# A change to a kernel

A Trainium2 kernel in Tile for eight cores. Each change is traced through the code before it is run; then its result is given, and at the end why.

## The inputs

From the reference program:

~~~python
kernel_name = 'mk_flamingo_gated_d1_seqx_r4_0c01fd'
~~~

The reference program's inputs, by name, type and shape, before any split over the cores:

~~~text
x: bfloat16 [16, 128, 256]
ctx_1024: bfloat16 [16, 128, 256]
g_xattn: bfloat16 [1]
g_ffn: bfloat16 [1]
L0_xattn_igate_w: bfloat16 [8, 768]
L0_xattn_igate_b: bfloat16 [8]
L0_xattn_fgate_w: bfloat16 [8, 768]
L0_xattn_fgate_b: bfloat16 [8]
L0_xattn_norm_w: bfloat16 [256]
L0_ffn_rw1: bfloat16 [256, 1024]
L0_ffn_rb1: bfloat16 [1024]
L0_ffn_rw2: bfloat16 [1024, 8]
L0_ffn_rb2: bfloat16 [8]
L0_ffn_ew1: bfloat16 [8, 256, 1024]
L0_ffn_eb1: bfloat16 [8, 1024]
L0_ffn_ew2: bfloat16 [8, 1024, 256]
L0_ffn_eb2: bfloat16 [8, 256]
~~~

## The kernel

This version passes the check below.

~~~python
import contextlib
import concourse.bass as bass
from concourse import mybir
from concourse.kernels.custom_comms.operand import get_peer_info
from concourse.libnrt import PhysicalAddress, logical_to_physical_core_id
F32 = mybir.dt.float32
BF16 = mybir.dt.bfloat16
F16 = mybir.dt.float16
I32 = mybir.dt.int32
U32 = mybir.dt.uint32
ALU = mybir.AluOpType
ACTF = mybir.ActivationFunctionType
AX = mybir.AxisListType
ENG = mybir.EngineType
CORES = ("core_a", "core_b", "hbm")
P = 128
NS = 520
ST = 104
NST = NS // ST
CAP = 1024.0
G = 40
def input_shard_spec():
    return {
        "x": (CORES, None, None),
        "ctx_1024": (CORES, None, None),
    }
def core(arm, logical):
    return PhysicalAddress.from_phys(logical_to_physical_core_id(logical, arm.node_id_4), node_id=arm.node_id_4)
def kernel(tc, ins, outs):
    nc = tc.nc
    out = outs[0]
    pid = nc.vector.partition_id()
    with (
        tc.sbuf_pool(name="const", bufs=1) as cp,
        tc.sbuf_pool(name="work", bufs=1) as wp,
        tc.sbuf_pool(name="hbuf", bufs=3) as hp,
        tc.psum_pool(name="psA", bufs=4) as pA,
        contextlib.ExitStack() as stack,
        tc.manual_schedule(engines={ENG.PE, ENG.Activation, ENG.DVE, ENG.Pool}),
    ):
        def bank(shape, dt=F32, name="pa"):
            return pA.tile(shape, dt, tag="a", name=name)
        xs = wp.tile([P, 2, 256], BF16, name="xs")
        cs = wp.tile([P, 2, 256], BF16, name="cs")
        nc.sync.dma_start(out=xs[:], in_=ins["x"].rearrange("b s c -> s b c"))
        nc.scalar.dma_start(out=cs[:], in_=ins["ctx_1024"].rearrange("b s c -> s b c"))
        gw = wp.tile([8, 2, 768], BF16, name="gw")
        nc.sync.dma_start(out=gw[:, 0, :], in_=ins["L0_xattn_igate_w"][:, :])
        nc.scalar.dma_start(out=gw[:, 1, :], in_=ins["L0_xattn_fgate_w"][:, :])
        brow = wp.tile([1, 160], BF16, name="brow")
        nc.vector.memset(brow[:], 0.0)
        wz = cp.tile([P, 512], BF16, name="wz")
        nc.vector.memset(wz[:], 0.0)
        ones = cp.tile([P, 256], BF16, name="ones")
        nc.vector.memset(ones[:], 1.0)
        nc.sync.dma_start(out=brow[0:1, 32:40], in_=ins["L0_xattn_igate_b"][:].unsqueeze(0))
        nc.scalar.dma_start(out=brow[0:1, 96:104], in_=ins["L0_xattn_fgate_b"][:].unsqueeze(0))
        nc.scalar.preload_act_table_set("natural_log_exp_and_others")
        eps = cp.tile([P, 1], F32, name="eps")
        nc.vector.memset(eps[:], 1e-5)
        one1 = cp.tile([P, 1], F32, name="one1")
        nc.vector.memset(one1[:], 1.0)
        epb = cp.tile([P, 1], F32, name="epb")
        nc.vector.memset(epb[:], 1e-6 * 1e-5 ** 0.5)
        onesf = cp.tile([P, P], F32, name="onesf")
        nc.vector.memset(onesf[:], 1.0)
        wT = wp.tile([P, 6, 160], BF16, name="wT")
        nc.vector.memset(wT[:], 0.0)
        ahl = wp.tile([P, P], BF16, name="ahl")
        nc.vector.memset(ahl[:], 0.0)
        mhl = wp.tile([P, P], BF16, name="mhl")
        nc.vector.memset(mhl[:], 0.0)
        rw1 = wp.tile([P, 2, 1024], BF16, name="rw1")
        nwg = wp.tile([P, 258], BF16, name="nwg")
        brows = wp.tile([P, P], BF16, name="brows")
        nc.vector.memset(brows[64:P, :], 0.0)
        rb2 = wp.tile([1, 8], BF16, name="rb2")
        rw2 = wp.tile([P, 8, 8], BF16, name="rw2")
        eb2 = wp.tile([8, 256], BF16, name="eb2")
        w1 = [wp.tile([P, 2, 1024], BF16, name=f"w1_{e}") for e in range(8)]
        w2 = [wp.tile([P, 8, 256], BF16, name=f"w2_{e}") for e in range(8)]
        def load_w(e):
            nc.sync.dma_start(out=w1[e][:], in_=ins["L0_ffn_ew1"][e].rearrange("(k p) h -> p k h", p=P))
            nc.sync.dma_start(out=w2[e][:], in_=ins["L0_ffn_ew2"][e].rearrange("(k p) c -> p k c", p=P))
        nc.sync.dma_start(out=rw1[:], in_=ins["L0_ffn_rw1"].rearrange("(k p) h -> p k h", p=P))
        nc.sync.dma_start(out=nwg[:, 256:257], in_=ins["g_xattn"][:].partition_broadcast(P))
        nc.sync.dma_start(out=nwg[:, 257:258], in_=ins["g_ffn"][:].partition_broadcast(P))
        nc.sync.dma_start(out=nwg[:, 0:256], in_=ins["L0_xattn_norm_w"][:].partition_broadcast(P))
        nc.sync.dma_start(out=brows[64:72, :], in_=ins["L0_ffn_rb1"][:].rearrange("(k p) -> k p", p=P))
        nc.sync.dma_start(out=brows[0:64, :], in_=ins["L0_ffn_eb1"].rearrange("e (k p) -> (e k) p", p=P))
        nc.sync.dma_start(out=rw2[:], in_=ins["L0_ffn_rw2"].rearrange("(k p) e -> p k e", p=P))
        load_w(0)
        nc.sync.dma_start(out=rb2[:], in_=ins["L0_ffn_rb2"][:].unsqueeze(0))
        nc.sync.dma_start(out=eb2[:], in_=ins["L0_ffn_eb2"][:, :])
        for e in range(1, 8):
            load_w(e)
        call = wp.tile([8, 8], BF16, name="call")
        every = [wp.tile([P, 8, 256], BF16, name=f"every{b}") for b in range(2)]
        cc = stack.enter_context(
            tc.collective(replica_groups=[list(range(8))], shared_outs=[call[:], every[0][:], every[1][:]], sems=3)
        )
        d0 = cp.tile([P, P], F32, name="d0")
        nc.gpsimd.iota(d0[:], [[1, P]], base=0, channel_multiplier=-1, allow_small_or_imprecise_dtypes=True)
        ident = cp.tile([P, P], BF16, name="ident")
        nc.vector.tensor_scalar(ident[:], d0[:], 0.0, None, ALU.is_equal)
        selv = cp.tile([P, 16], F32, name="selv")
        nc.gpsimd.iota(selv[:], [[-32, 2], [-1, 8]], base=0, channel_multiplier=1, allow_small_or_imprecise_dtypes=True)
        sel0 = cp.tile([P, 16], F32, name="sel0")
        nc.gpsimd.tensor_scalar(sel0[:], selv[:], 0.0, None, ALU.is_equal)
        sels = cp.tile([P, 16], F32, name="sels")
        nc.gpsimd.tensor_scalar(sels[:], selv[:], 64.0, None, ALU.is_equal)
        nc.gpsimd.tensor_tensor(sels[:], sels[:], sel0[:], ALU.add)
        sel = cp.tile([P, 16, P], BF16, name="sel")
        nc.gpsimd.tensor_copy(out=sel[:], in_=sels[:].unsqueeze(2).broadcast_to([P, 16, P]))
        sel5 = sel[:].rearrange("p (b c j) s -> p b c j s", b=2, c=2)
        vau = wp.tile([P, 2, 8, 33], BF16, name="vau")
        nc.gpsimd.memset(vau[:, :, :, 32:33], 1.0)
        vs = wp.tile([P, 2, 8], F32, name="vs")
        iota8 = cp.tile([P, 8], F32, name="iota8")
        nc.gpsimd.iota(iota8[:], [[1, 8]], base=0, channel_multiplier=0, allow_small_or_imprecise_dtypes=True)
        iota1 = cp.tile([P, 256], F16, name="iota1")
        nc.gpsimd.iota(iota1[:], [[1, 256]], base=1, channel_multiplier=0, allow_small_or_imprecise_dtypes=True)
        iotas = cp.tile([P, NS], F16, name="iotas")
        nc.gpsimd.iota(iotas[:], [[1, NS]], base=0, channel_multiplier=0, allow_small_or_imprecise_dtypes=True)
        tri = cp.tile([8, 8], F32, name="tri")
        nc.gpsimd.iota(tri[:], [[1, 8]], base=0, channel_multiplier=-1, allow_small_or_imprecise_dtypes=True)
        nc.gpsimd.tensor_scalar(tri[:], tri[:], 0.0, None, ALU.is_gt)
        trb = cp.tile([8, P], BF16, name="trb")
        slot = cp.tile([P, NST], F32, name="slot")
        nc.gpsimd.iota(slot[:], [[ST, NST]], base=0, channel_multiplier=1, allow_small_or_imprecise_dtypes=True)
        slot7 = cp.tile([P, 2], F32, name="slot7")
        nc.gpsimd.iota(slot7[:], [[P, 2]], base=0, channel_multiplier=1, allow_small_or_imprecise_dtypes=True)
        identf = cp.tile([P, P], F32, name="identf")
        nc.gpsimd.tensor_scalar(identf[:], d0[:], 0.0, None, ALU.is_equal)
        upper = cp.tile([P, P], BF16, name="upper")
        nc.gpsimd.tensor_scalar(upper[:], d0[:], 0.0, None, ALU.is_gt)
        mask = cp.tile([P, P], BF16, name="mask")
        st = {}
        def ln_stats(src, b, nm):
            if nm not in st:
                st[nm] = (
                    wp.tile([P, 2, 6], F32, name=f"st{nm}"),
                    wp.tile([P, 2, 2], F32, name=f"mv{nm}"),
                    wp.tile([P, 2], F32, name=f"rs{nm}"),
                )
            s_, mv, _ = st[nm]
            nc.vector.bn_stats(out=s_[:, b, :], in_=src[:, b, :])
            nc.vector.bn_aggr(out=mv[:, b, :], in_=s_[:, b, :])
        def ln_rstd(nm, bs=slice(0, 2)):
            _, mv, rs = st[nm]
            nc.scalar.activation(rs[:, bs], mv[:, bs, 1], ACTF.Ln, bias=eps[:])
            nc.scalar.activation(rs[:, bs], rs[:, bs], ACTF.Exp, scale=-0.5)
        def ln_apply(src, dst, b, nm, eng):
            _, mv, rs = st[nm]
            eng.tensor_scalar(dst[:, b, :], src[:, b, :], mv[:, b, 0:1], rs[:, b:b + 1], ALU.subtract, ALU.mult)
        with tc.psum_pool(name="psE", bufs=3) as pE, tc.psum_pool(name="psW", bufs=1) as pW:
            def small(shape, dt=F32, name="pe"):
                return pE.tile(shape, dt, tag="e", name=name)
            pwm = pW.tile([P, 512], F32, name="pwm")
            gates_ = []
            def warm(n, gate=None):
                for _ in range(n):
                    if gate is None:
                        nc.tensor.matmul(pwm[:], wz[:, 0:P], wz[:], start=True, stop=True)
                    else:
                        nc.tensor.matmul(pwm[0:1, :], gate[:], wz[:], start=True, stop=True)
            def gate():
                t = wp.tile([P, 1], BF16, name=f"gt{len(gates_)}")
                gates_.append(t)
                nc.vector.memset(t[:], 0.0)
                return t
            def tp(src, b, name):
                pt = small([P, 2, P], BF16, name=name)
                for c in range(2):
                    nc.tensor.transpose(pt[:, c, :], src[:, b, c * P:(c + 1) * P], ident[:])
                return pt
            cT = wp.tile([P, 2, 256], BF16, name="cT")
            qT = wp.tile([P, 2, 256], BF16, name="qT")
            q = wp.tile([P, 2, 256], BF16, name="q")
            xT = wp.tile([P, 2, 256], BF16, name="xT")
            warm(5)
            for b in range(2):
                ln_stats(xs, b, "1")
            ln_rstd("1")
            nc.vector.tensor_scalar(mask[:], d0[:], 0.0, -30000.0, ALU.is_lt, ALU.mult)
            for b in range(2):
                pt = tp(cs, b, "ptc")
                nc.vector.tensor_copy(out=cT[:, :, b * P:(b + 1) * P], in_=pt[:])
            pw = small([P, 6, 2, 8], BF16, name="pw")
            for j in range(6):
                for i in range(2):
                    nc.tensor.transpose(pw[:, j, i, :], gw[:, i, j * P:(j + 1) * P], ident[0:8, 0:8])
            nc.scalar.copy(wT[:, :, 32:160].rearrange("p j (g x) -> p j g x", x=64)[:, :, :, 0:8], pw[:])
            warm(3)
            pls = []
            def mask_mm():
                pl = bank([P, 2, 2, P], name="pl")
                nc.tensor.matmul(
                    pl[:].rearrange("p b c s -> p (b c) s"), ident[:],
                    mask[:].unsqueeze(1).broadcast_to([P, 4, P]), start=True, stop=False, skip_group_check=True,
                )
                pls.append(pl)
            mask_mm()
            for b in range(2):
                ln_apply(xs, q, b, "1", nc.vector)
            for b in range(2):
                pt = tp(q, b, "ptq")
                if b:
                    nc.scalar.copy(qT[:, :, b * P:(b + 1) * P], pt[:])
                else:
                    nc.vector.tensor_copy(out=qT[:, :, b * P:(b + 1) * P], in_=pt[:])
            for b in range(2):
                c3 = cs[:, b, :].rearrange("p (h d) -> p h d", d=32)
                nc.vector.tensor_reduce(vs[:, b, :], c3, AX.X, ALU.add)
            vw = wp.tile([P, 2, 8, 32], BF16, name="vw")
            nwt3 = nwg[:, 0:256].rearrange("p (h d) -> p h d", d=32)
            for b in range(2):
                c3 = cs[:, b, :].rearrange("p (h d) -> p h d", d=32)
                nc.vector.scalar_tensor_tensor(
                    vau[:, b, :, 0:32], vs[:, b, :].unsqueeze(2).broadcast_to([P, 8, 32]), -1.0 / 32, c3, ALU.mult, ALU.add
                )
                nc.gpsimd.tensor_tensor(vw[:, b], vau[:, b, :, 0:32], nwt3, ALU.mult)
            pg = small([P, P], name="pg")
            lst = [(brow[0:1, 32:160], ones[0:1, 0:P]), (brow[0:1, 0:P], ones[0:1, 0:P])]
            for j in (2, 3, 4, 5, 0, 1):
                for b in range(2):
                    lo = 32 - 32 * b
                    src = qT if j < 2 else cT
                    lst.append((wT[:, j, lo:lo + P], src[:, j % 2, b * P:(b + 1) * P]))
            for i, (l, r) in enumerate(lst):
                nc.tensor.matmul(pg[:], l, r, start=(i == 0), stop=(i == len(lst) - 1))
            fz = wp.tile([G, P], F32, name="fz")
            ab = wp.tile([G, P], F32, name="ab")
            ig = wp.tile([G, P], F32, name="ig")
            nc.scalar.activation(ab[:], pg[64:64 + G, :], ACTF.Abs)
            nc.scalar.activation(ab[:], ab[:], ACTF.Exp, scale=-1.0)
            nc.scalar.activation(ab[:], ab[:], ACTF.Ln, bias=one1[0:G, :])
            nc.vector.tensor_scalar(fz[:], pg[64:64 + G, :], 0.0, None, ALU.min)
            nc.vector.tensor_copy(out=ig[:], in_=pg[0:G, :])
            qk = []
            for j in range(4):
                pq = small([P, 2, 2, P], name="pq")
                for b in range(2):
                    for c in range(2):
                        nc.tensor.matmul(
                            pq[:, b, c, :],
                            cT[32 * j:32 * j + 32, c, b * P:(b + 1) * P],
                            qT[32 * j:32 * j + 32, c, b * P:(b + 1) * P],
                            start=True, stop=True,
                        )
                qs = wp.tile([P, 512], BF16, name=f"qk{j}")
                nc.scalar.activation(
                    qs[:], pq[:].rearrange("p b c s -> p (b c s)"), ACTF.Copy, scale=32.0 ** -0.5
                )
                qk.append(qs)
                if j < 3:
                    mask_mm()
            pb_ = small([P, 72], BF16, name="pbias")
            nc.tensor.transpose(pb_[:], brows[0:72, :], ident[0:72, 0:72])
            bcol = wp.tile([P, 72], F32, name="bcol")
            tg = wp.tile([P, 2], F32, name="tg")
            nc.scalar.activation(tg[:], nwg[:, 256:258], ACTF.Exp, scale=-2.0)
            lf = wp.tile([G, P], F32, name="lf")
            nc.vector.tensor_tensor(lf[:], fz[:], ab[:], ALU.subtract)
            F = wp.tile([G, P], F32, name="F")
            nc.vector.tensor_tensor_scan(F[:], onesf[0:G, :], lf[:], 0.0, ALU.mult, ALU.add)
            a = wp.tile([G, P], F32, name="a")
            nc.vector.tensor_tensor(a[:], ig[:], F[:], ALU.subtract)
            M = wp.tile([G, P], F32, name="M")
            nc.vector.tensor_tensor_scan(M[:], a[:], a[:], -3.0e38, ALU.max, ALU.max)
            nc.gpsimd.tensor_copy(out=ahl[0:G, :], in_=a[:])
            nc.gpsimd.tensor_tensor(ahl[64:64 + G, :], a[:], ahl[0:G, :], ALU.subtract)
            nc.vector.tensor_scalar(mhl[0:G, :], M[:], -1.0, None, ALU.mult)
            nc.vector.scalar_tensor_tensor(mhl[64:64 + G, :], M[:], -1.0, mhl[0:G, :], ALU.mult, ALU.subtract)
            mxd = wp.tile([G, P], F32, name="mxd")
            nc.vector.tensor_tensor(mxd[:], F[:], M[:], ALU.add)
            nc.vector.tensor_copy(out=bcol[:], in_=pb_[:])
            nc.gpsimd.tensor_scalar(tg[:], tg[:], 1.0, None, ALU.add)
            nc.vector.reciprocal(tg[:], tg[:])
            nc.gpsimd.tensor_scalar(tg[:], tg[:], 2.0, -1.0, ALU.mult, ALU.add)
            nc.vector.tensor_copy(out=trb[:], in_=tri[:, bass.ds(pid, 1)].broadcast_to([8, P]))
            for b in range(2):
                nc.gpsimd.memset(every[b][:], 0.0)
            eT7 = wp.tile([P, 2, 256], BF16, name="eT7")
            nc.gpsimd.memset(eT7[:], 0.0)
            eS = []
            for i in range(3):
                eS.append(wp.tile([P, 2, 256], BF16, name=f"eS{i}"))
                nc.gpsimd.memset(eS[i][:], 0.0)
            base = wp.tile([P, 9], F32, name="base")
            nc.gpsimd.memset(base[:, 0:1], 0.0)
            CT = []
            D = []
            for j in range(4):
                nc.tensor.matmul(pls[j][:], ahl[:], sel5[:, :, :, j, :], start=False, stop=False, skip_group_check=True)
                for b in range(2):
                    for c in range(2):
                        nc.tensor.matmul(
                            pls[j][:, b, c, :], sel5[:, b, c, j, :], mhl[:], start=False, stop=True, skip_group_check=True
                        )
                d = wp.tile([P, 512], BF16, name=f"D{j}")
                nc.scalar.activation(d[:], pls[j][:].rearrange("p b c s -> p (b c s)"), ACTF.Exp)
                D.append(d)
            for j in range(4):
                C = wp.tile([P, 2, 2, P], BF16, name=f"C{j}")
                nc.vector.tensor_tensor(C[:].rearrange("p b c s -> p (b c s)"), qk[j][:], D[j][:], ALU.mult)
                CT.append(C)
            pmx = small([P, G], name="pmx")
            nc.tensor.transpose(pmx[:], mxd[:], identf[0:G, 0:G])
            nx = wp.tile([P, 2, 8], F32, name="nx")
            for b in range(2):
                nc.scalar.activation(nx[:, b, :], pmx[:, 32 * b:32 * b + 8], ACTF.Exp, scale=-1.0)
            pcw = [bank([P, 8, 32], name="pcw") for b in range(2)]
            cv = [small([P, 8, 33], name="pc") for b in range(2)]
            for h in (0, 4, 1, 5, 2, 6, 3, 7):
                for b in range(2):
                    nc.tensor.matmul(cv[b][:, h, :], CT[h % 4][:, b, h // 4, :], vau[:, b, h, :], start=True, stop=True)
                    nc.tensor.matmul(pcw[b][:, h, :], CT[h % 4][:, b, h // 4, :], vw[:, b, h, :], start=True, stop=True)
            warm(7)
            nrm = wp.tile([P, 2, 8], F32, name="nrm")
            n2 = wp.tile([P, 2, 8], F32, name="n2")
            cw = wp.tile([P, 2, 8, 32], F32, name="cw")
            sq = wp.tile([P, 2, 8, 32], F32, name="sq")
            vr = wp.tile([P, 2, 8], F32, name="vr")
            x1 = wp.tile([P, 2, 256], F32, name="x1")
            xn = wp.tile([P, 2, 256], BF16, name="xn")
            def normalizer(b):
                nc.vector.scalar_tensor_tensor(nrm[:, b, :], cv[b][:, :, 32], -1.0, nx[:, b, :], ALU.mult, ALU.max)
                nc.vector.tensor_tensor(nrm[:, b, :], cv[b][:, :, 32], nrm[:, b, :], ALU.max)
            nc.scalar.activation(sq[:, 1], cv[1][:, :, 0:32], ACTF.Square)
            normalizer(0)
            nc.scalar.activation(sq[:, 0], cv[0][:, :, 0:32], ACTF.Square)
            normalizer(1)
            nc.scalar.activation(n2[:], nrm[:], ACTF.Square, bias=epb[:], scale=1e-5 ** 0.5)
            nc.scalar.activation(cw[:, 1], pcw[1][:], ACTF.Copy, scale=tg[:, 0:1])
            for b in (1, 0):
                nc.vector.tensor_reduce(vr[:, b, :], sq[:, b], AX.X, ALU.add)
            nc.vector.scalar_tensor_tensor(vr[:], vr[:], 1.0 / 32, n2[:], ALU.mult, ALU.add)
            nc.scalar.activation(vr[:], vr[:], ACTF.Ln)
            nc.scalar.activation(vr[:], vr[:], ACTF.Exp, scale=-0.5)
            warm(6, gate())
            nc.gpsimd.tensor_tensor(cw[:, 1], cw[:, 1], vr[:, 1, :].unsqueeze(2).broadcast_to([P, 8, 32]), ALU.mult)
            nc.gpsimd.tensor_tensor(x1[:, 1, :], cw[:, 1].rearrange("p h d -> p (h d)"), xs[:, 1, :], ALU.add)
            nc.vector.tensor_tensor(cw[:, 0], pcw[0][:], vr[:, 0, :].unsqueeze(2).broadcast_to([P, 8, 32]), ALU.mult)
            nc.vector.scalar_tensor_tensor(
                x1[:, 0, :], cw[:, 0].rearrange("p h d -> p (h d)"), tg[:, 0:1], xs[:, 0, :], ALU.mult, ALU.add
            )
            ln_stats(x1, 0, "2")
            ln_rstd("2", slice(0, 1))
            warm(4, gate())
            ln_stats(x1, 1, "2")
            ln_rstd("2", slice(1, 2))
            ln_apply(x1, xn, 0, "2", nc.vector)
            ln_apply(x1, xn, 1, "2", nc.vector)
            for b in range(2):
                pt = tp(xn, b, "ptx")
                if b:
                    nc.vector.tensor_copy(out=xT[:, :, b * P:(b + 1) * P], in_=pt[:])
                else:
                    nc.scalar.copy(xT[:, :, b * P:(b + 1) * P], pt[:])
            xh = wp.tile([P, 2, 256], BF16, name="xh")
            nc.gpsimd.tensor_copy(out=xh[:, 0, :], in_=x1[:, 1, :])
            nc.gpsimd.tensor_tensor(xh[:, 1, :], x1[:, 1, :], xh[:, 0, :], ALU.subtract)
            hr = wp.tile([P, 8, 256], BF16, name="hr")
            plg = [small([P, 8], name="plg") for b in range(2)]
            for b in range(2):
                nc.tensor.matmul(plg[b][:], ones[0:1, 0:P], rb2[:], start=True, stop=False)
            def logit(m):
                for b in range(2):
                    nc.tensor.matmul(plg[b][:], hr[:, m, b * P:(b + 1) * P], rw2[:, m, :], start=False, stop=(m == 7))
            for m in range(8):
                pr = bank([P, 256], name="pr")
                for k in range(2):
                    nc.tensor.matmul(pr[:], rw1[:, k, m * P:(m + 1) * P], xT[:, k, :], start=(k == 0), stop=(k == 1))
                if m % 2:
                    nc.vector.tensor_scalar(hr[:, m, :], pr[:], bcol[:, 64 + m:65 + m], 0.0, ALU.add, ALU.max)
                else:
                    nc.scalar.activation(hr[:, m, :], pr[:], ACTF.Relu, bias=bcol[:, 64 + m:65 + m])
                if m >= 4:
                    logit(m - 4)
            for m in range(4, 8):
                logit(m)
            warm(4)
            v8 = wp.tile([P, 2, 8], F32, name="v8")
            ix = wp.tile([P, 2, 8], U32, name="ix")
            for b in range(2):
                nc.vector.max(v8[:, b, :], plg[b][:])
            for b in range(2):
                nc.vector.max_index(ix[:, b, :], v8[:, b, :], plg[b][:])
            oh = wp.tile([P, 2, 2, 8], BF16, name="oh")
            nc.vector.tensor_tensor(
                oh[:],
                ix[:, :, 0:2].unsqueeze(3).broadcast_to([P, 2, 2, 8]),
                iota8[:].unsqueeze(1).unsqueeze(1).broadcast_to([P, 2, 2, 8]),
                ALU.is_equal,
            )
            mk = wp.tile([P, 2, 8], BF16, name="mk")
            nc.vector.tensor_tensor(mk[:], oh[:, :, 0, :], oh[:, :, 1, :], ALU.add)
            ppos = small([P, 3, 8], name="ppos")
            nc.tensor.matmul(ppos[:, 2, :], ones[:, 0:P], mk[:, 0, :], start=True, stop=False)
            nc.tensor.matmul(ppos[:, 2, :], ones[:, 0:P], mk[:, 1, :], start=False, stop=True)
            nc.tensor.matmul(ppos[:, 0, :], upper[:], mk[:, 0, :], start=True, stop=True)
            nc.tensor.matmul(ppos[:, 1, :], ones[:, 0:P], mk[:, 0, :], start=True, stop=False)
            nc.tensor.matmul(ppos[:, 1, :], upper[:], mk[:, 1, :], start=False, stop=True)
            meta = wp.tile([1, 8], I32, name="meta")
            nc.vector.tensor_scalar(meta[0:1, 0:8], ppos[0:1, 2, :], 1.0, None, ALU.max)
            posm = wp.tile([P, 2, 8], F32, name="posm")
            nc.vector.scalar_tensor_tensor(posm[:], ppos[:, 0:2, :], 1.0, mk[:], ALU.add, ALU.mult)
            cntm = wp.tile([1, 8], BF16, name="cntm")
            nc.vector.tensor_copy(out=cntm[:], in_=ppos[0:1, 2, :])
            nn = wp.tile([P, 8], F32, name="nn")
            nc.vector.tensor_scalar(nn[:], ppos[:, 2, :], 1.0, None, ALU.max)
        inc_n = cc.remote_dma_broadcast_einops(call[:], cntm[:], remote_sem=cc.sems[2], repeat="R p f -> S (R p) f")
        with (
            tc.psum_pool(name="psX", bufs=2, reuse_waits="tile") as pX,
            tc.psum_pool(name="psO", bufs=1, reuse_waits="tile") as pO,
        ):
            poT = []
            for i in range(2):
                t = pO.tile([P, 2, 256], F32, name=f"po{i}")
                nc.tensor.matmul(t[:].rearrange("p c n -> p (c n)"), wz[:, 0:P], wz[:], start=True, stop=True)
                poT.append(t)
            def mkPe(e):
                Pe = hp.tile([P, 2, 256], BF16, name="Pe", tag="Pe")
                for b in range(2):
                    nc.vector.tensor_scalar(Pe[:, b, :], iota1[:], posm[:, b, e:e + 1], None, ALU.is_equal)
                return Pe
            Pes = {0: mkPe(0)}
            reason = "counts of 256 tokens per expert, made above"
            _, ns = nc.values_load_multi_w_load_instructions(
                meta[0:1, 0:8], engines=[ENG.PE, ENG.Activation, ENG.DVE, ENG.Pool], min_val=1, max_val=256,
                skip_runtime_bounds_check_because=reason,
            )
            rT = [nc.tensor.shape_register(e) for e in range(8)]
            rA = [nc.scalar.shape_register(e) for e in range(8)]
            rB = [nc.scalar.shape_register(8 + e) for e in range(8)]
            rV = [nc.vector.shape_register(e) for e in range(8)]
            rW = {e: nc.vector.shape_register(8 + e) for e in (2, 5)}
            for g4 in range(2):
                es = range(4 * g4, 4 * g4 + 4)
                nc.tensor.move_shape([rT[e] for e in es], [[(1, ns[e])] for e in es])
                nc.scalar.move_shape([rA[e] for e in es], [[(1, ns[e]), (256, 2)] for e in es])
                nc.scalar.move_shape([rB[e] for e in es], [[(1, ns[e])] for e in es])
                nc.vector.move_shape([rV[e] for e in es], [[(1, ns[e])] for e in es])
            offs = [0]
            for e in range(6):
                offs.append(nc.s_assert_within(
                    offs[-1] + ns[e], 0, 512 + e, skip_runtime_bounds_check_because="the counts add up to 512 or less"
                ))
            eT = wp.tile([P, 2, NS + 256], BF16, name="eT")
            xes, hs = {}, {}
            def gather(e):
                px = pX.tile([P, 2, 256], F32, name="px", tag="x")
                for c in range(2):
                    for b in range(2):
                        nc.tensor.matmul(
                            px[:, c, :].shape_from_register(rT[e]),
                            xn[:, b, c * P:(c + 1) * P],
                            Pes[e][:, b, :].shape_from_register(rT[e]),
                            start=(b == 0), stop=(b == 1),
                        )
                xe = hp.tile([P, 2, 256], BF16, name="xe", tag="xe")
                nc.scalar.activation(xe[:].shape_from_register(rA[e]), px[:].shape_from_register(rA[e]), ACTF.Copy)
                xes[e] = xe
            def layer1(e):
                h = hp.tile([P, 8, 256], BF16, name="h", tag="h")
                hs[e] = h
                for m2 in range(4):
                    ph = bank([P, 2, 256], name="ph")
                    for mm in range(2):
                        m = 2 * m2 + mm
                        for k in range(2):
                            nc.tensor.matmul(
                                ph[:, mm, :].shape_from_register(rT[e]),
                                w1[e][:, k, m * P:(m + 1) * P],
                                xes[e][:, k, :].shape_from_register(rT[e]),
                                start=(k == 0), stop=(k == 1),
                            )
                    for mm in range(2):
                        m = 2 * m2 + mm
                        b_ = bcol[:, 8 * e + m:8 * e + m + 1]
                        if m2 % 2 == 0:
                            nc.vector.tensor_scalar(
                                h[:, m, :].shape_from_register(rV[e]), ph[:, mm, :].shape_from_register(rV[e]),
                                b_, 0.0, ALU.add, ALU.max,
                            )
                        else:
                            nc.scalar.activation(
                                h[:, m, :].shape_from_register(rB[e]), ph[:, mm, :].shape_from_register(rB[e]),
                                ACTF.Relu, bias=b_,
                            )
            def layer2(e):
                po = poT[e % 2]
                pos = [po[:, 0, :], po[:, 1, :]]
                if e == 7:
                    pos[1] = bank([P, 256], name="po7")[:]
                for c in range(2):
                    for k in range(8):
                        nc.tensor.matmul(
                            pos[c].shape_from_register(rT[e]),
                            w2[e][:, k, c * P:(c + 1) * P],
                            hs[e][:, k, :].shape_from_register(rT[e]),
                            start=(k == 0), stop=(k == 7),
                        )
                if e == 7:
                    nc.scalar.activation(
                        eT7[:, 0, :].shape_from_register(rB[7]), pos[0].shape_from_register(rB[7]), ACTF.Copy
                    )
                    nc.vector.tensor_copy(
                        out=eT7[:, 1, :].shape_from_register(rV[7]), in_=pos[1].shape_from_register(rV[7])
                    )
                    return
                dst = eT[:, :, bass.ds(offs[e], 256)]
                if e == 6:
                    nc.scalar.copy(dst, po[:])
                    return
                t = eS[e % 3]
                if e in (2, 5):
                    nc.vector.tensor_copy(out=t[:].shape_from_register(rW[e]), in_=po[:].shape_from_register(rW[e]))
                else:
                    nc.scalar.activation(t[:].shape_from_register(rA[e]), po[:].shape_from_register(rA[e]), ACTF.Copy)
                pend.append((dst, t))
            pend = []
            def compact():
                for dst, t in pend:
                    nc.gpsimd.tensor_copy(out=dst, in_=t[:])
                pend.clear()
            inc = wp.tile([P, 8], F32, name="inc")
            off = wp.tile([P, 8], F32, name="off")
            g = wp.tile([P, 2, 8], F32, name="g")
            gp = wp.tile([P, 2, 2, 8], F32, name="gp")
            gj = wp.tile([P, 2, 2], F32, name="gj")
            pb = wp.tile([P, 2, 2], F32, name="pb")
            def offsets():
                nc.vector.tensor_tensor_scan(inc[:], onesf[:, 0:8], nn[:], 0.0, ALU.mult, ALU.add)
                nc.vector.tensor_tensor(pb[:, :, 1], v8[:, :, 1], v8[:, :, 0], ALU.subtract)
                nc.scalar.activation(pb[:, :, 1], pb[:, :, 1], ACTF.Exp)
                nc.vector.tensor_tensor(off[:], inc[:], nn[:], ALU.subtract)
                nc.vector.scalar_tensor_tensor(
                    g[:], posm[:], -1.0, off[:].unsqueeze(1).broadcast_to([P, 2, 8]), ALU.add, ALU.add
                )
                nc.vector.memset(g[:, :, 7:8], 2.0 * NS)
                nc.vector.tensor_tensor(
                    ge[:], slot[:].unsqueeze(2).broadcast_to([P, NST, 8]), off[:].unsqueeze(1).broadcast_to([P, NST, 8]), ALU.is_ge
                )
                nc.vector.tensor_tensor(gp[:], oh[:], g[:].unsqueeze(2).broadcast_to([P, 2, 2, 8]), ALU.mult)
                nc.vector.tensor_scalar(pb[:, :, 0], pb[:, :, 1], 1.0, None, ALU.add)
                nc.vector.tensor_reduce(gj[:], gp[:], AX.X, ALU.add)
                nc.vector.reciprocal(pb[:, :, 0], pb[:, :, 0])
                nc.gpsimd.tensor_tensor(pb[:, :, 1], pb[:, :, 1], pb[:, :, 0], ALU.mult)
                nc.gpsimd.tensor_scalar(pb[:], pb[:], tg[:, 1:2], None, ALU.mult)
                nc.gpsimd.tensor_tensor(ohp[:], oh[:], pb[:].unsqueeze(3).broadcast_to([P, 2, 2, 8]), ALU.mult)
                nc.gpsimd.tensor_tensor(pd[:], ohp[:, :, 0, :], ohp[:, :, 1, :], ALU.add)
                nc.gpsimd.tensor_copy(out=pd7[:], in_=pd[:, :, 7])
            wd = wp.tile([P, 2, 8], BF16, name="wd")
            pd = wp.tile([P, 2, 8], F32, name="pd")
            pd7 = wp.tile([P, 2], BF16, name="pd7")
            ge = wp.tile([P, NST, 8], F32, name="ge")
            db = wp.tile([P, 8], F32, name="db")
            nb = wp.tile([P, NST], F32, name="nb")
            keep = wp.tile([P, NST], F32, name="keep")
            ohp = wp.tile([P, 2, 2, 8], F32, name="ohp")
            Gs = [[wp.tile([P, NS], BF16, name=f"G{b}{j}") for j in range(2)] for b in range(2)]
            def onehots(eng, b):
                for j in range(2):
                    eng.tensor_scalar(Gs[b][j][:], iotas[:], gj[:, b, j:j + 1], pb[:, b, j:j + 1], ALU.is_equal, ALU.mult)
            over = wp.tile([P, 2, 8], F32, name="over")
            def counts():
                pcn = pX.tile([P, 8], F32, tag="x", name="pcn")
                nc.tensor.matmul(pcn[:], trb[:], call[:], start=True, stop=True)
                nc.vector.scalar_tensor_tensor(
                    over[:], posm[:], -CAP, pcn[:].unsqueeze(1).broadcast_to([P, 2, 8]), ALU.add, ALU.add
                )
                nc.vector.tensor_tensor(base[:, 1:9], off[:], pcn[:], ALU.subtract)
                nc.vector.tensor_scalar(keep7[:], slot7[:], pcn[:, 7:8], CAP, ALU.add, ALU.is_lt)
            def weights():
                nc.gpsimd.tensor_tensor(db[:], base[:, 1:9], base[:, 0:8], ALU.subtract)
                nc.gpsimd.tensor_scalar(over[:], over[:], 0.5, None, ALU.is_lt)
                nc.gpsimd.tensor_tensor(wd[:], over[:], pd[:], ALU.mult)
                nc.gpsimd.tensor_tensor(ge[:], ge[:], db[:].unsqueeze(1).broadcast_to([P, NST, 8]), ALU.mult)
            def keeps():
                nc.vector.tensor_reduce(nb[:], ge[:], AX.X, ALU.add)
                nc.vector.scalar_tensor_tensor(keep[:], slot[:], -CAP, nb[:], ALU.add, ALU.is_lt)
            GT = wp.tile([ST, NST, 2, P], BF16, name="GT")
            wdT = wp.tile([8, 2, P], BF16, name="wdT")
            GT7 = wp.tile([P, 2, 2, P], BF16, name="GT7")
            keep7 = wp.tile([P, 2], F32, name="keep7")
            wsl7 = wp.tile([P, 2], F32, name="wsl7")
            def onehot_T7(ts):
                for t in ts:
                    pt = pX.tile([P, 2, P], BF16, tag="x", name="ppt7")
                    for b in range(2):
                        nc.tensor.transpose(pt[:, b, :], Pes[7][:, b, t * P:(t + 1) * P], ident[:])
                    if t:
                        nc.vector.tensor_copy(out=GT7[:, t], in_=pt[:])
                    else:
                        nc.scalar.copy(GT7[:, t], pt[:])
            def onehot_T(s):
                pt = pX.tile([ST, 2, P], F32, tag="x", name="ppt")
                for b in range(2):
                    for j in range(2):
                        nc.tensor.matmul(pt[:, b, :], Gs[b][j][:, s * ST:(s + 1) * ST], ident[:], start=(j == 0), stop=(j == 1))
                if s % 2:
                    nc.vector.tensor_copy(out=GT[:, s], in_=pt[:])
                else:
                    nc.scalar.copy(GT[:, s], pt[:])
            def slot_weights():
                pt = pX.tile([P, 2, P], BF16, tag="x", name="pwd")
                for b in range(2):
                    nc.tensor.transpose(pt[0:8, b, :], wd[:, b, :], ident[:])
                nc.vector.tensor_copy(out=wdT[:], in_=pt[0:8])
            def slot_weights7():
                ps = pX.tile([P, 8], F32, tag="x", name="pws")
                for t in range(2):
                    for b in range(2):
                        nc.tensor.matmul(
                            ps[:, t:t + 1], Pes[7][:, b, t * P:(t + 1) * P], pd7[:, b:b + 1],
                            start=(b == 0), stop=(b == 1),
                        )
                nc.vector.tensor_tensor(wsl7[:], ps[:, 0:2], keep7[:], ALU.mult)
            eo = wp.tile([ST, NST, 256], BF16, name="eo")
            y = wp.tile([P, 2, 256], BF16, name="y")
            eo7 = wp.tile([P, 2, 256], BF16, name="eo7")
            def scaled(dst, pt, w, dve):
                pf = pt if isinstance(pt, bass.AP) else pt[:]
                if dve:
                    nc.vector.tensor_scalar(dst, pf, w, None, ALU.mult)
                else:
                    nc.scalar.activation(dst, pf, ACTF.Copy, scale=w)
            def combine(s, bs=(0, 1)):
                for b in bs:
                    nc.tensor.matmul(py[b][:], GT[:, s, b, :], eo[:, s, :], start=False, stop=False)
            def turn(pt, src, s, n):
                for c in range(2):
                    if pt.dtype == F32:
                        nc.tensor.matmul(
                            pt[:, c * P:(c + 1) * P], src[:, c, s * n:(s + 1) * n], ident[:], start=True, stop=True
                        )
                    else:
                        nc.tensor.transpose(pt[:, c * P:(c + 1) * P], src[:, c, s * n:(s + 1) * n], ident[:])
            def split(s):
                if s == 3:
                    pet = poT[0][0:ST, 0, :]
                else:
                    pet = bank([ST, 256], BF16, name="pet") if s == 2 else pX.tile([ST, 256], BF16, tag="x", name="pet")
                turn(pet, eT, s, ST)
                scaled(eo[:, s, :], pet, keep[0:ST, s:s + 1], s % 2 == 0)
            gather(0)
            Pes[1] = mkPe(1)
            for e in (6, 7):
                Pes[e] = wp.tile([P, 2, 256], BF16, name=f"Pe{e}")
                for b in range(2):
                    nc.gpsimd.tensor_scalar(Pes[e][:, b, :], iota1[:], posm[:, b, e:e + 1], None, ALU.is_equal)
            gather(1)
            Pes[2] = mkPe(2)
            layer1(0)
            nc.vector.move_shape([rW[e] for e in (2, 5)], [[(1, ns[e]), (256, 2)] for e in (2, 5)])
            offsets()
            for e in range(8):
                if e + 2 < 8:
                    gather(e + 2)
                if e + 3 < 6:
                    Pes[e + 3] = mkPe(e + 3)
                if e + 1 < 8:
                    layer1(e + 1)
                if e == 1:
                    onehot_T7((0,))
                if e == 2:
                    cc.wait_inc(cc.sems[2], inc_n, acquire=[call[:]])
                    counts()
                    for b in range(2):
                        onehots(nc.vector, b)
                    weights()
                    onehot_T7((1,))
                if e == 4:
                    keeps()
                if e == 6:
                    slot_weights()
                for s in {3: (0,), 4: (1,), 5: (3,)}.get(e, ()):
                    onehot_T(s)
                if 3 <= e < 7:
                    nc.tensor.matmul(poT[e % 2][:].rearrange("p c n -> p (c n)"), wz[:, 0:P], wz[:], start=True, stop=True)
                layer2(e)
                compact()
                if e == 2:
                    slot_weights7()
                for s in {4: (2,), 5: (4,)}.get(e, ()):
                    onehot_T(s)
            py = [bank([P, 256], name="py") for b in range(2)]
            for b in range(2):
                nc.tensor.matmul(py[b][:], wdT[:, b, :], eb2[:], start=True, stop=False)
                for i in range(2 * b):
                    nc.tensor.matmul(py[b][:], ident[:], xh[:, i, :], start=False, stop=False)
            for s in range(4):
                split(s)
            split(4)
            combine(0)
            combine(1)
            for t in range(2):
                pet = poT[0][:, 1, :] if t else pX.tile([P, 256], BF16, tag="x", name="pet7")
                turn(pet, eT7, t, P)
                scaled(eo7[:, t, :], pet, wsl7[:, t:t + 1], t == 0)
                combine(2 + t)
            combine(4)
            for b in range(2):
                for t in range(2):
                    nc.tensor.matmul(py[b][:], GT7[:, t, b, :], eo7[:, t, :], start=False, stop=(t == 1))
            nc.vector.tensor_tensor(y[:, 0, :], py[0][:], x1[:, 0, :], ALU.add)
            nc.scalar.copy(y[:, 1, :], py[1][:])
        for arm in tc.SwitchCoreId([ENG.Pool], n=512):
            rank = arm.logical % 8
            to = core(arm, arm.logical - rank)
            for b in range(2):
                cc.remote_dma(
                    every[b][:, rank, :], y[:, b, :], remote_sem=cc.sems[b],
                    pid=to.pnc, routing_id=to.rid, dma_engine_mask=get_peer_info(arm.pa, to).peer_dma_mask,
                )
            if rank == 0:
                got = sum(get_peer_info(core(arm, arm.logical + r), to).peer_dma_mask.bit_count() for r in range(8))
                for b in range(2):
                    cc.wait_inc(cc.sems[b], got, acquire=[every[b][:]])
        for b in range(2):
            nc.sync.dma_start(out=out.rearrange("(r b) s c -> b s r c", b=2)[b], in_=every[b][:])
~~~

## The check

Each version is built for the chip and then run in the instruction-level simulator with its race detector on. The run must end, and the outputs must be finite and agree with the reference within bounds. A version can fail by a data race, a semaphore race, a deadlock, NaN or inf, wrong values, a read of memory that it has not written, or a refusal by the build. The simulator fills memory that was never written with NaN and refuses most reads of bytes that still belong to an earlier tile. Tile gives a tile its slot at its first write; tiles of one tag take their slots in the order in which the code first writes them, while other ready work may be reordered; a deadlock over slots is found when the kernel is built. The race detector takes semaphore waits and drains, with what follows from them, as order. Queue order serves between TensorE's matmuls and transposes, except in the row-tile case below; on another engine it does not order a compute instruction's write after an earlier compute instruction's read, whatever the distance. It also counts as data races, when nothing orders them, two engines on one PSUM bank and 32-partition quadrant, reads included; two matmuls from different row tiles of one tiling mode into one bank and quadrant; and two Pool instructions in which different Q7 cores both read or both write the same 16 partitions, the cores being counted from each operand's start partition. A wait on an engine's compute instruction covers its earlier compute instructions. Most reads of SBUF or PSUM bytes last written under another tensor's name are refused, padding included.

## Change 1, to the kernel above

~~~diff
--- before.py
+++ after.py
@@ -14,8 +14,8 @@
 ENG = mybir.EngineType
 CORES = ("core_a", "core_b", "hbm")
 P = 128
-NS = 520
-ST = 104
+NS = 512
+ST = 128
 NST = NS // ST
 CAP = 1024.0
 G = 40
@@ -358,9 +358,6 @@
                     nc.vector.tensor_copy(out=xT[:, :, b * P:(b + 1) * P], in_=pt[:])
                 else:
                     nc.scalar.copy(xT[:, :, b * P:(b + 1) * P], pt[:])
-            xh = wp.tile([P, 2, 256], BF16, name="xh")
-            nc.gpsimd.tensor_copy(out=xh[:, 0, :], in_=x1[:, 1, :])
-            nc.gpsimd.tensor_tensor(xh[:, 1, :], x1[:, 1, :], xh[:, 0, :], ALU.subtract)
             hr = wp.tile([P, 8, 256], BF16, name="hr")
             plg = [small([P, 8], name="plg") for b in range(2)]
             for b in range(2):
@@ -409,7 +406,7 @@
             cntm = wp.tile([1, 8], BF16, name="cntm")
             nc.vector.tensor_copy(out=cntm[:], in_=ppos[0:1, 2, :])
             nn = wp.tile([P, 8], F32, name="nn")
-            nc.vector.tensor_scalar(nn[:], ppos[:, 2, :], 1.0, None, ALU.max)
+            nc.vector.tensor_copy(out=nn[:], in_=ppos[:, 2, :])
         inc_n = cc.remote_dma_broadcast_einops(call[:], cntm[:], remote_sem=cc.sems[2], repeat="R p f -> S (R p) f")
         with (
             tc.psum_pool(name="psX", bufs=2, reuse_waits="tile") as pX,
@@ -428,7 +425,7 @@
             Pes = {0: mkPe(0)}
             reason = "counts of 256 tokens per expert, made above"
             _, ns = nc.values_load_multi_w_load_instructions(
-                meta[0:1, 0:8], engines=[ENG.PE, ENG.Activation, ENG.DVE, ENG.Pool], min_val=1, max_val=256,
+                meta[0:1, 0:8], engines=[ENG.PE, ENG.Activation, ENG.DVE], min_val=1, max_val=256,
                 skip_runtime_bounds_check_because=reason,
             )
             rT = [nc.tensor.shape_register(e) for e in range(8)]
@@ -442,11 +439,6 @@
                 nc.scalar.move_shape([rA[e] for e in es], [[(1, ns[e]), (256, 2)] for e in es])
                 nc.scalar.move_shape([rB[e] for e in es], [[(1, ns[e])] for e in es])
                 nc.vector.move_shape([rV[e] for e in es], [[(1, ns[e])] for e in es])
-            offs = [0]
-            for e in range(6):
-                offs.append(nc.s_assert_within(
-                    offs[-1] + ns[e], 0, 512 + e, skip_runtime_bounds_check_because="the counts add up to 512 or less"
-                ))
             eT = wp.tile([P, 2, NS + 256], BF16, name="eT")
             xes, hs = {}, {}
             def gather(e):
@@ -492,7 +484,7 @@
             def layer2(e):
                 po = poT[e % 2]
                 pos = [po[:, 0, :], po[:, 1, :]]
-                if e == 7:
+                if e >= 6:
                     pos[1] = bank([P, 256], name="po7")[:]
                 for c in range(2):
                     for k in range(8):
@@ -512,7 +504,8 @@
                     return
                 dst = eT[:, :, bass.ds(offs[e], 256)]
                 if e == 6:
-                    nc.scalar.copy(dst, po[:])
+                    nc.scalar.copy(dst[:, 0, :], pos[0])
+                    nc.vector.tensor_copy(out=dst[:, 1, :], in_=pos[1])
                     return
                 t = eS[e % 3]
                 if e in (2, 5):
@@ -530,12 +523,15 @@
             g = wp.tile([P, 2, 8], F32, name="g")
             gp = wp.tile([P, 2, 2, 8], F32, name="gp")
             gj = wp.tile([P, 2, 2], F32, name="gj")
+            offI = wp.tile([1, 8], I32, name="offI")
+            offs = []
             pb = wp.tile([P, 2, 2], F32, name="pb")
             def offsets():
                 nc.vector.tensor_tensor_scan(inc[:], onesf[:, 0:8], nn[:], 0.0, ALU.mult, ALU.add)
                 nc.vector.tensor_tensor(pb[:, :, 1], v8[:, :, 1], v8[:, :, 0], ALU.subtract)
                 nc.scalar.activation(pb[:, :, 1], pb[:, :, 1], ACTF.Exp)
                 nc.vector.tensor_tensor(off[:], inc[:], nn[:], ALU.subtract)
+                nc.vector.tensor_copy(out=offI[:], in_=off[0:1, :])
                 nc.vector.scalar_tensor_tensor(
                     g[:], posm[:], -1.0, off[:].unsqueeze(1).broadcast_to([P, 2, 8]), ALU.add, ALU.add
                 )
@@ -640,7 +636,7 @@
                         nc.tensor.transpose(pt[:, c * P:(c + 1) * P], src[:, c, s * n:(s + 1) * n], ident[:])
             def split(s):
                 if s == 3:
-                    pet = poT[0][0:ST, 0, :]
+                    pet = poT[0][:, 0, :]
                 else:
                     pet = bank([ST, 256], BF16, name="pet") if s == 2 else pX.tile([ST, 256], BF16, tag="x", name="pet")
                 turn(pet, eT, s, ST)
@@ -656,6 +652,15 @@
             layer1(0)
             nc.vector.move_shape([rW[e] for e in (2, 5)], [[(1, ns[e]), (256, 2)] for e in (2, 5)])
             offsets()
+            reason = "the counts add up to 512"
+            _, offs = nc.values_load_multi_w_load_instructions(
+                offI[0:1, 0:6], engines=[ENG.Pool], min_val=0, max_val=NS, skip_runtime_bounds_check_because=reason
+            )
+            _, off6 = nc.values_load_multi_w_load_instructions(
+                offI[0:1, 6:7], engines=[ENG.Activation, ENG.DVE], min_val=0, max_val=NS,
+                skip_runtime_bounds_check_because=reason,
+            )
+            offs = list(offs) + list(off6)
             for e in range(8):
                 if e + 2 < 8:
                     gather(e + 2)
@@ -676,7 +681,7 @@
                     keeps()
                 if e == 6:
                     slot_weights()
-                for s in {3: (0,), 4: (1,), 5: (3,)}.get(e, ()):
+                for s in {3: (0,), 4: (1,), 5: (2,)}.get(e, ()):
                     onehot_T(s)
                 if 3 <= e < 7:
                     nc.tensor.matmul(poT[e % 2][:].rearrange("p c n -> p (c n)"), wz[:, 0:P], wz[:], start=True, stop=True)
@@ -684,29 +689,23 @@
                 compact()
                 if e == 2:
                     slot_weights7()
-                for s in {4: (2,), 5: (4,)}.get(e, ()):
+                for s in {5: (3,)}.get(e, ()):
                     onehot_T(s)
             py = [bank([P, 256], name="py") for b in range(2)]
             for b in range(2):
                 nc.tensor.matmul(py[b][:], wdT[:, b, :], eb2[:], start=True, stop=False)
-                for i in range(2 * b):
-                    nc.tensor.matmul(py[b][:], ident[:], xh[:, i, :], start=False, stop=False)
-            for s in range(4):
+            for s in range(NST):
                 split(s)
-            split(4)
-            combine(0)
-            combine(1)
             for t in range(2):
-                pet = poT[0][:, 1, :] if t else pX.tile([P, 256], BF16, tag="x", name="pet7")
+                pet = bank([P, 256], BF16, name="pet7") if t else pX.tile([P, 256], BF16, tag="x", name="pet7")
                 turn(pet, eT7, t, P)
                 scaled(eo7[:, t, :], pet, wsl7[:, t:t + 1], t == 0)
-                combine(2 + t)
-            combine(4)
+            for s in range(NST):
+                combine(s)
             for b in range(2):
                 for t in range(2):
                     nc.tensor.matmul(py[b][:], GT7[:, t, b, :], eo7[:, t, :], start=False, stop=(t == 1))
-            nc.vector.tensor_tensor(y[:, 0, :], py[0][:], x1[:, 0, :], ALU.add)
-            nc.scalar.copy(y[:, 1, :], py[1][:])
+                nc.vector.tensor_tensor(y[:, b, :], py[b][:], x1[:, b, :], ALU.add)
         for arm in tc.SwitchCoreId([ENG.Pool], n=512):
             rank = arm.logical % 8
             to = core(arm, arm.logical - rank)
~~~

### Trace

1. The hunks, in order.
- Constants: `NS` 520→512, `ST` 104→128, `NST` 5→4. Touches `iotas`, `slot`, `Gs`, `ge`, `nb`, `keep`, `GT`, `eo`, `eT`.
- `xh` and its two Pool instructions go.
- `nn` becomes a plain copy of the count instead of max(count, 1).
- The `ns` load drops Pool; the summed `offs` go.
- `layer2`: expert 6 also takes `bank(..., name="po7")` for its second half, and its copy is split between ACT (`pos[0]`) and DVE (`pos[1]`).
- New tile `offI` and list `offs`; a DVE conversion of `off[0:1, :]`.
- `split(3)` uses `poT[0][:, 0, :]`.
- Two value loads from `offI`: six onto Pool, one onto ACT and DVE.
- `onehot_T` calls are redistributed: 0, 1, 2 before `layer2(3)`, `(4)`, `(5)`, and 3 after `layer2(5)`.
- Tail: all splits, then expert 7's two blocks (`pet7` from tag "a" for t=1), then all combines; the residual is added on DVE for both b.

2. Constants. `iotas` runs 0..511, exact enough in F16 since it already ran to 519. `slot` has base step 128 and four columns: 0..511. `GT` is [128,4,2,128] and `eo` is [128,4,256], so partitions reach 128, which is legal. The `pt` of `onehot_T` is [128,2,128] F32, 1 KiB, inside one 2 KiB bank. The disable value for expert 7 is `2.0 * NS` = 1024, outside 0..511. Space shrinks, apart from a 32-byte `offI`. Closed.

3. Removed `xh`. Its readers were the `for i in range(2 * b)` matmuls, which are removed in the same diff. The residual for b=1 now comes from `x1[:, 1, :]`, written by Pool before `ln_stats(x1, 1, "2")`. DVE takes `py[b]` (PSUM) and `x1` (SBUF), so only one PSUM tensor input. Closed.

4. `nn` against `meta`. Does an empty expert disagree? `meta` stays max(count, 1), so ns=1, while `off` advances by 0. The empty expert has an all-zero `Pe`, so its one column holds only bias-derived values, placed at the same offset as the next expert. The next expert writes over it: `compact` runs for 0..5 in order on Pool, then expert 6 writes. A token that points to that column through `g` belongs to the next expert, because `g` comes from `posm` and `off`. If the run reaches expert 7's start, that column has no one-hot entry. Closed.

5. Offsets. `offI` is written by DVE inside `offsets()` before both loads. `offs` is rebound in `kernel`, and `layer2` reads it as a free variable when called, after the rebinding. It has seven entries, and expert 7 returns before `offs[e]`. Pool uses entries 0..5 in `compact`; ACT and DVE use entry 6. Highest column: 512+256 = 768 = `NS + 256`. In bounds. No remaining user of `ns` on Pool is printed: `rT`, `rA`, `rB`, `rV`, `rW` are PE, ACT and DVE. Closed.

6. `layer2(6)`. The lines before it, for e=6, are
`nc.tensor.matmul(poT[e % 2][:].rearrange("p c n -> p (c n)"), wz[:, 0:P], wz[:], start=True, stop=True)`,
which zeroes all 512 columns of `poT[0]`. Then `pos = [po[:, 0, :], po[:, 1, :]]`, and, new for e=6, `pos[1] = bank([P, 256], name="po7")[:]`.
The writes are `pos[c].shape_from_register(rT[e])` with `rT[6]` = `(1, ns[6])`: columns 0..ns[6]−1 of each half.
The reads are `nc.scalar.copy(dst[:, 0, :], pos[0])` and `nc.vector.tensor_copy(out=dst[:, 1, :], in_=pos[1])`. `dst` is 256 columns wide, and neither read carries a shape register.

7. Is every byte of those reads written under the tile's name? For `pos[0]`, yes: the zeroing matmul wrote columns 0..511 of `poT[0]`, and ns[6] columns were replaced. For `pos[1]`, the tile is new. Its first write is the k=0 matmul over ns[6] columns, and all eight k passes cover the same columns. Nothing zeroes the rest; the zeroing matmul targets `poT[0]`, whose second half is now unused by expert 6. With an example count of 64, columns 64..255 are read without a write.

8. Does `start=True` fill the others? The Trainium skill's page on PSUM says the first matmul clears has_written bits over the bank, not the data, so bytes it does not write keep their old contents. They are therefore not made zero.

9. What do those columns hold? Tag "a" has four slots. They were used by four `pl` of 512 columns at first write, then `pcw`, `pr` of 256 columns, and many `ph`. By expert 6 every slot has carried earlier tiles whose full width was written, `pl` among them. So the columns beyond ns[6] were last written under another tensor's name. The check refuses such a read.

10. Could ns[6] be 256? The eight counts sum to 512 over 256 tokens with two choices each. It needs every token to choose expert 6. The passing code also reads `eT` up to column 519 while expert 6 ends at its offset +256, so its experts 6 and 7 together cannot be that large: offs[6]+256 ≥ 520 gives offs[6] ≥ 264, so n6+n7 is at most about 250. Hence ns[6] is below 256, and the unwritten tail exists on every schedule.

11. Compare expert 7, which shares the `po7` name: its DVE read uses `pos[1].shape_from_register(rV[7])`, confined to the written columns. Expert 6 lacks that.

12. Slots. In "a": po7(6), po7(7), `py`, `py`, then `pet` at s=2 and `pet7`. `pet` needs one of the two `po7` released; both are read before the tail. Two `py` stay live, leaving two slots. PSUM totals 4+2+2 = 8 banks. No cycle appears.

13. `split(3)` writes F32 matmuls into `poT[0][:, 0, :]`, whose last reader is the ACT copy of expert 6; the dependence is tracked by Tile. `eT` columns 0..511 are covered, since offs[6]+256 ≥ 520 by step 10's bound (empty experts would shift this by at most a few columns). `pet7` at t=1 is BF16 in its own bank, written fully by two transposes. `combine` reads `GT` 0..3, each written before the tail. Closed.

14. Engine legality of step 6: DVE reads PSUM and writes SBUF, legal; its offset is loaded on DVE. Nothing printed makes the build refuse it, so the refusal would come when the copy is executed.

15. Ranking. The one certain fault is the full-width DVE read of the fresh `po7` tile for expert 6, beyond ns[6]. It is met before the tail and the final sends. The bytes belong to earlier tiles, so a refused read is forecast rather than wrong values; `pl` and others filled the slots.

Verdict before the run: it reads memory that it has not written, or goes out of bounds (chance of passing: 4 in 100).

### Result

The version read memory that it had not written, or went out of bounds.

~~~text
concourse.bass_interp.WorkerFailure: Worker process crashed during simulation: 1 (exit code 1), 2 (exit code 1), 3 (exit code 1), 4 (exit code 1), 5 (exit code 1), 6 (exit code 1), 7 (exit code 1), 8 (exit code 1)
Worker 1 raised RuntimeError: Attempt to read data for psum tensor po7_1232 (id: 86) accessed memory that's potentially conflicting with
- pr_556 (line 42, id: 30)
- ph_883 (line 42, id: 50)
- ph_1206 (line 42, 
~~~

## Why change 1 failed

Another version passed the same check. Against the failing version:

~~~diff
--- before.py
+++ after.py
@@ -486,6 +486,8 @@
                 pos = [po[:, 0, :], po[:, 1, :]]
                 if e >= 6:
                     pos[1] = bank([P, 256], name="po7")[:]
+                if e == 6:
+                    nc.tensor.matmul(pos[1], wz[:, 0:P], wz[:, 0:256], start=True, stop=True)
                 for c in range(2):
                     for k in range(8):
                         nc.tensor.matmul(
@@ -683,7 +685,7 @@
                     slot_weights()
                 for s in {3: (0,), 4: (1,), 5: (2,)}.get(e, ()):
                     onehot_T(s)
-                if 3 <= e < 7:
+                if 3 <= e < 6:
                     nc.tensor.matmul(poT[e % 2][:].rearrange("p c n -> p (c n)"), wz[:, 0:P], wz[:], start=True, stop=True)
                 layer2(e)
                 compact()
~~~

Change 1 sends expert 6's second half to a fresh bank, `pos[1] = bank([P, 256], name="po7")[:]`. Its only writers are the eight matmuls into `pos[c].shape_from_register(rT[e])`, which write columns 0 to `ns[6]`-1. Then `nc.vector.tensor_copy(out=dst[:, 1, :], in_=pos[1])` reads all 256 columns. The rest were last written under other names in tag "a". The message names the reading tensor, `po7_1232`, and the owners `pr_556`, `ph_883` and `ph_1206`. It does not name the instruction; it is expert 6's copy, since expert 7's is limited by `rV[7]` to the `ns[7]` columns that its matmuls wrote, and the repair's added write, made for `e == 6` alone, ended the refusal.

The deciding rule is the check's: most reads of SBUF or PSUM bytes last written under another tensor's name are refused. The PSUM page adds that `first_mm` clears bits, not data, so `start=True` fills nothing outside the columns that its matmul writes. The passing kernel was protected because `nc.scalar.copy(dst, po[:])` read `poT[0]`, which the zero matmuls had written whole under its own name.

The repair's `nc.tensor.matmul(pos[1], wz[:, 0:P], wz[:, 0:256], start=True, stop=True)` writes every column first: a cure, since the tail becomes defined zeros. Its other hunk drops the zeroing of `poT[0]` before expert 6; that read stays legal, because `poT[0]` was written whole under its own name when it was made and again before expert 4.

On a chip, not run, probably only the checker objects. The stale words are finite `pr` or `ph` sums; they reach `eT` only past expert 6's slots, where `Gs` is zero because expert 7's `g` is set to `2.0 * NS`. That is read from the code.

The trace in hindsight. Steps 6 to 9 decided it: the fresh `po7` has `ns[6]` written columns against a 256-column read, `first_mm` fills nothing, and the slot carries older tiles. The message confirms `pr` and `ph` as owners; `pl` and `pcw` do not show in its printed part. Step 10 rests on an inference from the passing run, not on printed counts: 512-264 = 248 agrees with its "at most about 250", and the result settles that some of the 256 columns were unwritten. Step 12's bank sum, 4+2+2 = 8, holds, and no slot cycle appeared, since simulation was reached.

To carry over. When a change moves a result from a tile that is zeroed whole into a fresh PSUM tile, compare the columns its register-shaped matmuls write with the columns the evacuating copy reads; the zeroing of the old tile does not follow it.
